# A change to a kernel

A Trainium2 kernel in raw Bass. Each change is traced through the code before it is run; then its result is given, and at the end why.

## The inputs

From the reference program:

~~~python
kernel_name = 'mk_decoder_preln_d1_seqx_r4_095a4c'
~~~

The reference program's inputs, by name, type and shape:

~~~text
x: float32 [4, 1024, 256]
ctx_1024: float32 [4, 77, 256]
L0_attn_qkv_w: float32 [768, 256]
L0_attn_qkv_b: float32 [768]
L0_attn_out_w: float32 [256, 256]
L0_attn_out_b: float32 [256]
L0_xattn_Wq: float32 [256, 256]
L0_xattn_bq: float32 [256]
L0_xattn_Wk: float32 [256, 256]
L0_xattn_bk: float32 [256]
L0_xattn_Wv: float32 [256, 256]
L0_xattn_bv: float32 [256]
L0_xattn_Wo: float32 [256, 256]
L0_xattn_bo: float32 [256]
L0_ffn_W_router: float32 [256, 8]
L0_ffn_b_router: float32 [8]
L0_ffn_W1: float32 [8, 256, 1024]
L0_ffn_b1: float32 [8, 1024]
L0_ffn_W2: float32 [8, 1024, 256]
L0_ffn_b2: float32 [8, 256]
~~~

## The kernel

This version passes the check below. Parts that the changes do not touch are left out, as marked.

~~~python
from collections import Counter
from contextlib import ExitStack
import numpy as np
import concourse.bass as bass
from concourse import mybir
F32 = mybir.dt.float32
F32R = mybir.dt.float32r
F16 = mybir.dt.float16
BF16 = mybir.dt.bfloat16
I32 = mybir.dt.int32
ALU = mybir.AluOpType
ACT = mybir.ActivationFunctionType
AX = mybir.AxisListType
P = 128
NB, S, D = 4, 1024, 256
NH, DH = 16, 16
CTX = 77
NE, FF = 8, 1024
TOPK = 2
EPS = 1e-5
NT = S // P
DC = D // P
FC = FF // P
BANK = 512
NCH = S // BANK
HG = 4
NG = NH // HG
LAST = NB * NG - 1
TOK = NB * S
NTT = TOK // P
NBLK = (TOK * TOPK) // P + NE - 1
REGION = TOK + P
NIDLE = NE - 1
NROW = NE * REGION + NIDLE * P
VW = DH + 1
CT = 32
TOKEN, CODE, SECOND, MORE = range(D, D + 4)
SENT = D + 4
NSUB = S // (2 * P)
NPART = 3
PAIRS = [(0, 0), (0, 1), (0, 2), (1, 0), (1, 1), (2, 0)]
SPECIAL = len(PAIRS) * DH
MAX_ROW = SPECIAL + 4 * NSUB
ROWS = MAX_ROW + NPART
TWO_ONES = float(np.array(0x3F803F80, np.uint32).view(np.float32))
NSET = 3
NREST = 3
NSCORE, NMAX, NBACK = 3, 2, 2
FIRST_BANKS = 4
AV_BANK = NSCORE + NMAX + NBACK
NPROB = 8
UNITS = HG * NCH * NT
LEAD = 14
PACE_DONE = (4.0, 3.6, 3.6, 5.4)
PACE_NEXT = (2.4, 2.4, 2.4, 0.0)
MOST = 12
MOST_AHEAD = 40
TAKES = {
# ... lines 59 to 70 left out
READS = {"aggr": ["stats"], "rstd": ["aggr"], "shift": ["rstd"], "norm": ["shift"], "x_high": ["x_turn"], "x_low": ["x_high"], "proj": ["x_low"], "vproj": ["x_low"], "out": ["turned"],
# ... lines 72 to 76 left out
LANES = ("stats", "aggr", "rstd", "shift", "norm", "turn", "turned")
HOP = 0.15
NX, NY, NW = 5, 2, 3
EARLY = ((NB - 1) * S * TOPK - NE * (P - 1)) // P
FINE = 22
NPARTS = 3
TABLES = ((0, EARLY), (EARLY, NBLK))
TABLE_PARTS = 6
FIRST_ALONE = 3 * UNITS // 4
WHOLE, FORE, AFT = (0, NT), (0, NT // 2), (NT // 2, NT)
EMPTIED = {"max": "maxed", "x_turn": "x_low", "max_turn": "nrow", "turn": "turned", "proj": "rest", "vproj": "values",
# ... lines 88 to 90 left out
PARTS = {"proj": (DC, 8), "vproj": (2, 9), "out": (2, 11), "cross": (2, 18), "cross_out": (2, 16), "logits": (2, 12)}
LAST_UNIT = LAST * UNITS
assert LAST_UNIT % NSCORE == 0
def score_bank(u):
    return u % NSCORE if u < LAST_UNIT else (u - LAST_UNIT) % (NSCORE + NMAX)
def read_before(u):
    if u < NSCORE or LAST_UNIT + NSCORE <= u < LAST_UNIT + NSCORE + NMAX:
        return None
    return u - NSCORE if u < LAST_UNIT + NSCORE else u - NSCORE - NMAX
class Plan:
    def __init__(self):
        self.steps = []
# ... lines 103 to 105 left out
        self.before = {}
# ... lines 107 to 109 left out
        self.after = {}
        self.open = False
        self.at = dict.fromkeys(TAKES, 0.0)
        self.made = {}
        self.emptied = {}
    def add(self, *step):
        self.take(step)
        self.counts[step[0]] += 1
        self.number[step] = self.counts[step[0]]
        self.steps.append(step)
    def kind(self, name, step):
        return (name, step[1]) if name in LANES and step[0] in LANES else name
    def ready(self, *step):
        if step[0] == "x_turn":
            return self.made.get(("norm", "pre"), 0.0) + HOP
        read = ["on" if step[1] == "on" else "norm"] if step[0] == "turn" else READS.get(step[0], [])
        return max([self.made.get(self.kind(name, step), 0.0) + HOP for name in read], default=0.0)
    def room(self):
        ring = self.rings["back"]
        return self.emptied.get((EMPTIED[ring[-NBACK][0]], *ring[-NBACK][1:]), float("inf")) if len(ring) >= NBACK else 0.0
    def take(self, step):
        for engine, kinds in TAKES.items():
            if step[0] in kinds:
                start = max(self.at[engine], self.at["pe"], self.ready(*step))
                if step[0] == "score" and read_before(self.counts["score"]) is not None:
                    start = max(start, self.emptied["exp", read_before(self.counts["score"])])
                self.fills(step)
                if step in self.place and self.emptier(*step):
                    start = max(start, self.emptied[self.emptier(*step)])
                self.at[engine] = start + kinds[step[0]]
                self.made[self.kind(step[0], step)] = self.at[engine]
                self.emptied[("exp", self.counts["exp"]) if step[0] == "exp" else step] = self.at[engine] + HOP
    @property
    def pe(self):
        return self.at["pe"]
    def fills(self, step):
        if step[0] in EMPTIED and step not in self.place and step[0:2] != ("x_turn", 0):
            ring = self.ring(step)
            self.place[step] = len(ring)
            ring.append(step)
            self.before[step] = self.holder.get(self.bank(*step))
            self.holder[self.bank(*step)] = step
    def ring(self, step):
        return self.rings["max" if step[0] == "max" else "back"]
    def parts(self, step):
        return PARTS.get(step[0], (1, 0))[0]
    def add_part(self, i, *step):
        self.open = i < self.parts(step) - 1
        if not self.open:
            self.add(*step)
        else:
            self.take(step)
            self.steps.append(("part", i, *step))
    def upto(self, *step):
        return self.number[step]
    def bank(self, *step):
        if step[0] == "max":
            return self.max_bank(step[1], self.place[step])
        if step[0:2] == ("x_turn", 0):
            return step[2] + DC * step[3]
        return NSCORE + NMAX + self.place[step] % NBACK
    def max_bank(self, G, place):
        return place % FIRST_BANKS if G == 0 else NSCORE + place % NMAX
    def emptier(self, *step):
        before = self.before.get(step)
        return (EMPTIED[before[0]], *before[1:]) if before else None
def maxima_of(G):
    if G:
        return [(hh, qt, kc) for hh in range(HG) for qt in range(NT) for kc in range(NCH)]
    halves = [(0, 0), (0, 1), (1, 0), (1, 1)]
    return [(hh, NT // 2 * q + qt, kc) for q, kc in halves for hh in range(HG) for qt in range(NT // 2)]
def pause(steps):
    for _ in range(steps):
        yield 0
def plan():
    p = Plan()
    add = p.add
    users = {"done": [None, None], "next": None}
    def in_parts(*step):
        for i in range(p.parts(step)):
            p.add_part(i, *step)
            if i < p.parts(step) - 1:
                yield PARTS[step[0]][1]
    def until(*step):
        while now["running"] and p.ready(*step) > p.pe + 0.2:
            yield 0
    def room():
        while now["running"] and p.room() > p.pe + 0.2:
            yield 0
    def slack(engine):
        if now["running"] and p.at[engine] > p.pe + 0.6:
            yield 0
    def layer_norm(which, b, tiles, at_once=None):
        for tt in range(*tiles):
            add("stats", which, b, tt)
            yield from slack("dve")
        add("aggr", which, b, tiles)
        add("rstd", which, b, tiles)
        yield from until("shift", which)
        add("shift", which, b, tiles)
        yield from until("norm", which)
        for tt in range(*(at_once or tiles)):
            add("norm", which, b, tt)
            yield from slack("act")
    def turn(which, b, tiles):
        mine = users["done"]
        for c in range(DC):
            for four in range(tiles[0] // 4, tiles[1] // 4):
                if c == 0 and mine[four]:
                    p.free["turned", which, b, c, four] = mine[four]
                yield from until("turn", which)
                yield from room()
                add("turn", which, b, c, four)
                add("turned", which, b, c, four)
                yield 6
    def x_parts(b, c, four):
        if c == 0 and users["next"]:
            p.free["x_high", b, c, four] = users["next"]
        yield from until("x_turn")
        if b:
            yield from room()
        add("x_turn", b, c, four)
        add("x_high", b, c, four)
        empty("x_low", b, c, four)
        yield 6
    def project(b, mo, a, ch):
        yield from until("proj")
        yield from room()
        yield from in_parts("proj", b, mo, a, ch)
        add("high", b, mo, a, ch)
        for kind in ("rest", "mid", "low"):
            empty(kind, b, mo, a, ch)
        yield 8
    def project_values(b, two):
        yield from room()
        yield from in_parts("vproj", b, two)
        empty("values", b, two)
        yield 9
# ... lines 248 to 295 left out
    def stage_out(b, mo):
        yield from pause(5)
        add("stage", b, mo)
        yield from pause(4)
        split.add((b, mo))
        spread_when_ready()
# ... lines 302 to 306 left out
        for which in range(2):
# ... lines 308 to 331 left out
        yield from turn("on", b, tiles)
# ... lines 333 to 407 left out
    def scatters(b):
        for tt in range(NT):
            for which in range(TOPK):
                while p.pe < p.made.get("scatter", 0.0) + 0.7:
                    yield
                add("scatter", b, tt, which)
                p.after["scatter", b, tt, which] = p.counts["exp"]
                yield
    def table(which):
        for i in range(TABLE_PARTS):
            add("table", which, i)
            yield 0
    def turn_block(n):
        add("xi_turn", n)
        add("xi_turned", n)
    def up_half(n, half):
        add("up", n, half)
        add(("hid_fore", "hid_aft")[half], n)
    def split_rows(n, half):
        add("hid_high", n, half)
        add("hid_low", n, half)
    def blocks():
# ... lines 430 to 435 left out
        for n in range(NBLK):
            if n + NW < NBLK:
                add("load", n + NW)
            if n + 1 < NBLK:
                for half in range(2):
                    up_half(n + 1, half)
                    if n + 1 >= FINE and half == 0:
                        split_rows(n + 1, 0)
                    yield
            if n + 2 < NBLK:
                turn_block(n + 2)
            if FINE <= n + NPARTS - 1 < NBLK and n + 1 > FINE:
                add("w2_low", n + NPARTS - 1)
            if FINE <= n + 1 < NBLK:
                split_rows(n + 1, 1)
            add("down", n)
            add("yo", n)
            if FINE <= n + 1 < NBLK:
                assert n == FINE - 1 or ("table", 1, TABLE_PARTS - 1) in p.number
                add("yo_weight", n + 1)
            add("added", n)
            if FINE <= n + NPARTS < NBLK:
                assert ("scatter", NB - 1, NT - 1, TOPK - 1) in p.number
                add("w2_high", n + NPARTS)
                if n + NPARTS < FINE + 2:
                    add("w2_low", n + NPARTS)
            yield
    def done_batches():
        for b in range(1, NB):
            while now["ended"] < NG * b:
                yield 0
            yield from complete(b - 1, WHOLE)
        while ("on", LAST, 0) not in p.number:
            yield 0
        yield from complete(NB - 1, FORE)
    def next_batches():
        for b in range(1, NB):
            while now["ended"] < NG * (b - 1) or p.pe < landed + 10.0:
                yield 0
            yield from prepare(b)
    def spread_when_ready():
        while now["spread"] < NB * NG:
            G = now["spread"]
            if (G >= NSET and now["ended"] <= G - NSET) or (G // NG, G % NG * HG // 8) not in split:
                return
            add("spread", G)
            now["spread"] += 1
    def row_maxima(G):
        for hh, qt, kc in maxima_of(G):
            add("max", G, hh, qt, kc)
            add("maxed", G, hh, qt, kc)
            now["maxima"] += 1
            yield
        add("nmax", G)
        placing.append(row_place(G))
    def row_place(G):
        while p.ready("max_turn") > p.pe + 0.2 or p.room() > p.pe + 0.2:
            yield
        add("max_turn", G)
        yield
        add("nrow", G)
        add("max_rows", G)
    def all_maxima():
        for G in range(1, NB * NG):
            while now["spread"] <= G:
                yield
            yield from row_maxima(G)
    def finish(G, ch):
        add("av", G, ch)
        yield
        while p.ready("av_turn") > p.pe + 0.2 or p.room() > p.pe + 0.2:
            yield
        add("av_turn", G, ch)
        yield
        add("on", G, ch)
    def step_on(parts):
        if parts and not p.open and next(parts[0], "end") == "end":
            parts.pop(0)
# ... lines 514 to 516 left out
    def empty(*step):
        if now["late"]:
            emptying.append(step)
        else:
            add(*step)
    def flush():
        for step in emptying:
            add(*step)
        emptying.clear()
    def bank_free():
        place = len(p.rings["max"])
        before = p.holder.get(p.max_bank(place // UNITS, place))
        return before is None or p.emptied["maxed", *before[1:]] <= p.pe + 0.1
# ... lines 530 to 540 left out
    landed = float("inf")
# ... lines 542 to 590 left out
    def maximum(least):
        ahead = now["maxima"] - now["unit"] - UNITS
        if ahead < least or ahead < MOST_AHEAD and bank_free():
            next(maxima, None)
# ... lines 595 to 597 left out
        def unit(ch, kt, hh):
            add("score", G, ch, kt, hh)
            add("exp", G, ch, kt, hh)
            now["unit"] += 1
            for _ in range(2):
                left = UNITS - now["maxima"] % UNITS
                maximum(LEAD - min(left // 3, 8))
            flush()
            step_on(placing)
            step_on(staging)
            step_on(scattering)
# ... lines 609 to 647 left out
    landed = p.made["scatter"] + 7.0
# ... lines 649 to 664 left out
PREFETCH = {LAST - 3: [("w2", n) for n in range(4)], LAST - 2: [("w2", n) for n in range(4, 8)],
            LAST - 1: [("b1", None), ("b2", None)]}
NWEIGHTS = sum(len(parts) for parts in PREFETCH.values())
def build(nc, t):
    p = plan()
    with ExitStack() as ctx:
# ... lines 671 to 678 left out
        sem = {n: ctx.enter_context(nc.semaphore(n)) for n in names}
        ps = ctx.enter_context(nc.psum_tensor("ps", [P, 8, BANK], F32))
        dram = lambda name, shape: nc.dram_tensor(name, shape, F32, kind="Internal").ap()
        rows_in = dram("expert_rows", [NROW, SENT])
        kspec_dram = nc.dram_tensor("key_special_rows", [NH * DH, S], BF16, kind="Internal").ap()
        qspec_dram = nc.dram_tensor("query_special_rows", [DH, S], BF16, kind="Internal").ap()
        stage = nc.dram_tensor("parts_of_rows", [2, 2, NPART, D, S], BF16, kind="Internal").ap()
        sb = lambda name, shape, dt=F32: ctx.enter_context(nc.sbuf_tensor(name, shape, dt))
        ident = sb("ident", [P, P])
        steps = sb("steps", [P, P])
# ... lines 689 to 692 left out
        row_of = sb("row_of", [P, NBLK], I32)
        with ExitStack() as stack:
            sb = lambda name, shape, dt=F32: stack.enter_context(nc.sbuf_tensor(name, shape, dt))
# ... lines 696 to 710 left out
            on = sb("on", [P, NT, D])
# ... lines 712 to 742 left out
        with ExitStack() as stack:
            sb = lambda name, shape, dt=F32: stack.enter_context(nc.sbuf_tensor(name, shape, dt))
            w2 = sb("w2", [P, NE, FC, D])
            more_than, past = (sb(n, [P, EARLY * NE]) for n in ("more_than", "past"))
# ... lines 747 to 759 left out
            landed_of = sb("landed_of", [P, NBLK], I32)
# ... lines 761 to 778 left out
        def piece(w, i):
            if i == DC:
                return w[:, :, 2 * D:3 * D]
            return w[:, :, 0:2 * D].rearrange("p c (a m n) -> p c a m n", a=2, m=DC)[:, :, :, i, :]
        NC = NB * CTX
# ... lines 784 to 789 left out
        FIRST_ROWS = 16 * (2 * len(PAIRS) + 1)
# ... lines 791 to 798 left out
        def wait_staged(e, b, mo):
            if (b, mo) == (0, 0):
                e.wait_ge(sem["first_q"], 16 * NPART * NCH)
                e.wait_ge(sem["first_k"], 16 * NPART * NCH)
            else:
                e.wait_ge(sem[f"staged{mo}"], staged_in(b, mo))
        def landed(e, n):
            e.wait_ge(sem[f"added{n % 2}"], 16 * (n // 2 + 1))
        second_layer = lambda expert, chunks: w2[:, bass.ds(expert, 1), chunks, :].rearrange("p a c f -> p (a c) f")
        block = ctx.enter_context(nc.Block())
        @block.sync
        def _(e):
            def position_rows(i):
                for hh in range(HG):
                    e.dma_start(qa[i][SPECIAL:MAX_ROW, hh, :], qspec_dram).then_inc(sem["q_specials"], 16)
            def first_layer(n):
                of = e.value_load(expert_of[0:1, n:n + 1], min_val=0, max_val=NE - 1)
                e.dma_start(w1_now[n % NW][:, :, :], t["w1"][bass.ds(of, 1)].rearrange("a (c p) f -> p (a c) f", p=P)).then_inc(sem[f"w1_in{n % NW}"], 16)
# ... lines 817 to 820 left out
            e.dma_start(bqk[:, :, :], t["bqk"]).then_inc(sem["proj_in"], 16)
            e.dma_start(bv_all[:, :], t["bv"].broadcast_to([P, D])).then_inc(sem["proj_in"], 16)
            for kind, *k in p.steps:
                if kind == "specials":
                    e.dma_start(kraw, t["c_kspec"].rearrange("(a p) n -> p a n", p=P)).then_inc(sem["special_in"], 16)
                    e.dma_start(qraw, t["c_qspec"]).then_inc(sem["special_in"], 16)
                    e.dma_start(ramp_in, t["c_ramps"].rearrange("a p n -> p a n")).then_inc(sem["special_in"], 16)
                    e.dma_start(slope_in, t["c_slopes"].broadcast_to([P, NH])).then_inc(sem["special_in"], 16)
                    e.wait_ge(sem["specials_rounded"], 2)
                    e.dma_start(kspec_dram.rearrange("(a p) n -> p a n", p=P), kround).then_inc(sem["special_out"], 16)
# ... lines 831 to 835 left out
                elif kind == "late_in":
                    e.dma_start(wo[:, :, :], t["wo"].rearrange("(c p) n -> p c n", p=P)).then_inc(sem["late_in"], 16)
                    e.dma_start(bo_all[:, :], t["bo"].broadcast_to([P, D])).then_inc(sem["late_in"], 16)
                    e.dma_start(xbo_all[:, :], t["xbo"].broadcast_to([P, D])).then_inc(sem["late_in"], 16)
                    e.dma_start(wr[:, :, :], t["wr"].rearrange("(c p) n -> p c n", p=P)).then_inc(sem["late_in"], 16)
                    e.dma_start(br_all[:, :], t["br"].broadcast_to([P, NE])).then_inc(sem["late_in"], 16)
                    e.dma_start(earlier[:, :], t["c_low"]).then_inc(sem["late_in"], 16)
                    e.dma_start(steps[:, :], t["c_first"]).then_inc(sem["late_in"], 16)
                elif kind == "route_setup":
                    e.wait_ge(sem["zeroed"], 1)
                    for n in range(NIDLE):
                        e.dma_start(rows_in[NE * REGION + n * P:NE * REGION + (n + 1) * P, :], no_rows[:, :]).then_inc(sem["idle_zeroed"], 16)
                    e.dma_start(t["out"][TOK:TOK + P, :], no_rows[:, 0:D]).then_inc(sem["idle_zeroed"], 16)
                elif kind == "spread":
                    G, = k
# ... lines 851 to 889 left out
                elif kind == "max_rows":
                    G, = k
# ... lines 892 to 898 left out
                elif kind == "prefetch" and k[0] in PREFETCH:
                    G, = k
                    for made in range(LAST - NG + 1, LAST + 1):
                        e.wait_ge(sem[f"spread{made % NSET}"], spread_in(made))
                    e.wait_ge(sem["attend"], attend_of(G, NCH - 1, NT - 1))
                    e.wait_ge(sem["vproj"], p.upto("vproj", NB - 1, NT // 2 - 1))
                    for name, n in PREFETCH[G]:
# ... lines 906 to 909 left out
                        else:
                            e.dma_start(b2_all[:, :, :].rearrange("p n f -> p (n f)"), t["b2"].broadcast_to([P, NE * D])).then_inc(sem["weights_in"], 16)
                elif kind == "zeros":
                    n, = k
# ... lines 914 to 938 left out
        def _(e):
            def down_in_parts(n, bank):
                m = n - FINE
                e.wait_ge(sem["w2_low"], m + 1)
                for c in range(FC):
                    if c % (FC // 2) == 0:
                        e.wait_ge(sem["hid_low"], 2 * m + 1 + c // (FC // 2))
                    products = ((hid_high, w2_high), (hid_high, w2_low), (hid_low, w2_high))
                    for i, (rows, weights) in enumerate(products):
                        last = e.matmul(ps[:, bank, 0:D], rows[n % 2][:, c, :], weights[n % NPARTS][:, c, :],
                                        start=(c == 0 and i == 0), stop=(c == FC - 1 and i == 2))
                last.then_inc(sem["down"], 1)
            def side_bank(*step, first=True):
                before = p.emptier(*step)
                if before and first:
                    e.wait_ge(sem[before[0]], p.upto(*before))
                return p.bank(*step)
            for kind, *k in p.steps:
# ... lines 957 to 999 left out
                elif kind == "max":
# ... lines 1001 to 1017 left out
                    if qt // 4 == kc:
                        m = e.matmul(ps[:, bank, (qt % 4) * P:(qt % 4 + 1) * P], slopes[:, g * HG + hh, :], ramps[:, 1 - qt % 2, :],
                                     start=False, stop=True, skip_group_check=True)
                    m.then_inc(sem["max"], 1)
                elif kind == "max_turn":
                    G, = k
# ... lines 1024 to 1029 left out
                        e.wait_ge(sem["on"], p.upto("on", NG * b + NG - 1, four))
# ... lines 1031 to 1201 left out
                elif kind == "down":
# ... lines 1203 to 1210 left out
                    else:
                        e.wait_ge(sem["yo"], n if n < FINE else n - 1)
                    if n >= FINE:
                        down_in_parts(n, down_bank(n))
# ... lines 1215 to 1228 left out
            def first_keys(ch):
                cols = slice(ch * BANK, (ch + 1) * BANK)
                e.wait_ge(sem["first_k"], 16 * NPART * (ch + 1))
                for j, (_, of_k) in enumerate(PAIRS):
                    e.dma_start(ka[0][DH * j:DH * (j + 1), :, cols], by_row(stage[0, 1, of_k, 0:HG * DH, cols])).then_inc(sem[("first_rows", "spread0")[ch]], 16)
# ... lines 1234 to 1377 left out
        def weigh(e, n, then, fronts=None):
            w, x = weight[n % NY], xi[n % NX]
            e.wait_ge(sem[f"slots_in{n % NX}"], 16 * (n // NX + 1))
            if n < FINE:
                then(e.scalar_tensor_tensor(out=w[:, :], in0=x[:, CODE:CODE + 1], scalar=code_of[:, n:n + 1], in1=x[:, MORE:MORE + 1],
                                            op0=ALU.is_equal, op1=ALU.mult))
            else:
                then(e.tensor_scalar(w[:, :], x[:, CODE:CODE + 1], code_of[:, n:n + 1], None, ALU.is_equal))
                then(e.tensor_tensor(w[:, :], w[:, :], x[:, MORE:MORE + 1], ALU.mult))
            if fronts:
                e.wait_ge(*fronts)
            return e.tensor_tensor(w[:, :], w[:, :], x[:, SECOND:SECOND + 1], ALU.add)
        def split_rest(e, kind, b, mo, a, ch):
            n, cols = p.upto("rest", b, mo, a, ch), slice(ch * BANK, (ch + 1) * BANK)
            if kind == "mid":
                if (a, ch) == (0, 0) and b:
                    wait_staged(e, b - 1, mo)
                e.wait_ge(sem["rest"], n)
                e.tensor_copy(split[1][a][:, mo, cols], rest_of[n % NREST][:, :]).then_inc(sem["mid"], 1)
            else:
                e.wait_ge(sem["mid"], n)
                e.tensor_tensor(split[2][a][:, mo, cols], rest_of[n % NREST][:, :], split[1][a][:, mo, cols], ALU.subtract).then_inc(sem["low"], 1)
        @block.vector
        def _(e):
            links = [0]
            def then(ins):
                links[0] += 1
                ins.then_inc(sem["chain"], 1)
                e.wait_ge(sem["chain"], links[0])
            e.memset(minus_half[:, :], -0.5)
            e.memset(ones_row[:, :], 1.0).then_inc(sem["first_set"], 1)
            for kind, *k in p.steps:
                if kind == "maxed":
                    G, hh, qt, kc = k
                    if G == 0:
                        if qt % 2:
                            e.wait_ge(sem["max"], p.upto("max", *k))
                            bank, at = p.bank("max", *k), hh * NT + qt
                            e.tensor_reduce(rmax[:, 0, at - 1:at + 1, kc], ps[:, bank - 1:bank + 1, :], AX.X, ALU.max).then_inc(sem["maxed"], 2)
                        continue
                    e.wait_ge(sem["max"], p.upto("max", *k))
                    e.tensor_reduce(rmax[:, G % 2, hh * NT + qt, kc:kc + 1], ps[:, p.bank("max", *k), :], AX.X, ALU.max).then_inc(sem["maxed"], 1)
                elif kind == "nmax":
                    G, = k
                    e.wait_ge(sem["maxed"], HG * NT * NCH * (G + 1))
                    e.tensor_reduce(nmax[:, :], rmax[:, G % 2, :, :], AX.X, ALU.max).then_inc(sem["nmax"], 1)
                elif kind == "nrow":
                    G, = k
# ... lines 1426 to 1431 left out
                    then(e.tensor_copy(nparts[:, 1, :], nrest[:, :]))
                    e.tensor_tensor(nparts[:, 2, :], nrest[:, :], nparts[:, 1, :], ALU.subtract).then_inc(sem["nrow"], 1)
                elif kind == "on":
                    G, ch = k
# ... lines 1436 to 1440 left out
                        e.wait_ge(sem["on"], p.upto("on", G, ch) - 1)
                    heads = ps[:, p.bank("av_turn", *k), :].rearrange("p (n c) -> p n c", c=CT)
                    then(e.reciprocal(rden[:, :], heads[:, :, DH]))
                    e.tensor_tensor(
                        on[:, 4 * ch:4 * ch + 4, g * HG * DH:(g + 1) * HG * DH].rearrange("p t (h d) -> p t h d", h=HG),
                        heads[:, :, 0:DH].rearrange("p (t h) d -> p t h d", h=HG),
                        rden[:, :].rearrange("p (t h) -> p t h", h=HG).unsqueeze(3).broadcast_to([P, 4, HG, DH]), ALU.mult).then_inc(sem["on"], 1)
                elif kind == "stats":
                    which, b, tt = k
# ... lines 1450 to 1467 left out
                elif kind == "shift":
# ... lines 1469 to 1472 left out
                    e.scalar_tensor_tensor(out=shift2[i][:, part], in0=mv2[i][:, part, 0], scalar=-1.0, in1=rstd2[i][:, part],
                                           op0=ALU.mult, op1=ALU.mult).then_inc(sem["shift"], 1)
                elif kind == "specials":
                    e.wait_ge(sem["special_in"], 64)
# ... lines 1477 to 1482 left out
                elif kind == "w_low":
                    i, = k
                    e.wait_ge(sem["w_high"], i + 1)
                    e.tensor_tensor(piece(wqkv_low, i), piece(wqkv, i), piece(wqkv_high, i).bitcast(F32), ALU.subtract).then_inc(sem["w_low"], 1)
                elif kind == "x_low":
                    b, c, four = k
                    e.wait_ge(sem["x_high"], p.upto("x_high", *k))
                    e.tensor_tensor(x_low_of(b, four)[:, c, :], ps[:, p.bank("x_turn", *k), :], x_high_of(b, four)[:, c, :].bitcast(F32),
                                    ALU.subtract).then_inc(sem["x_low"], 1)
                elif kind == "rest":
                    b, mo, a, ch = k
# ... lines 1494 to 1497 left out
                    e.scalar_tensor_tensor(out=rest_of[n % NREST][:, :], in0=ps[:, p.bank("proj", *k), :], scalar=bqk[:, a, mo:mo + 1],
                                           in1=split[0][a][:, mo, ch * BANK:(ch + 1) * BANK], op0=ALU.add, op1=ALU.subtract).then_inc(sem["rest"], 1)
                elif kind in ("mid", "low") and k[0:2] == [0, 0]:
                    split_rest(e, kind, *k)
# ... lines 1502 to 1515 left out
                elif kind in ("add1", "add2"):
                    b, two = k
                    made, bias_in = ("out", "bias1") if kind == "add1" else ("cross_out", "bias2")
                    if two == 0 or two == 2 and b == NB - 1:
                        e.wait_ge(sem[bias_in], p.upto(bias_in, b, NT - 1 if b < NB - 1 else 2 * two + 3))
                    e.wait_ge(sem[made], p.upto(made, *k))
                    rows = flat(xr[:, 2 * two:2 * two + 2, :])
                    e.tensor_tensor(rows, ps[:, p.bank(made, *k), :], rows, ALU.add).then_inc(sem[kind], 1)
                elif kind == "cross_max":
                    b, four = k
# ... lines 1526 to 1530 left out
                    then(e.tensor_reduce(smax[:, fours], scv, AX.X, ALU.max))
                    e.tensor_tensor(sc[:, fours, :], scv, smax[:, fours].unsqueeze(2).broadcast_to([P, 4, CTX]), ALU.subtract).then_inc(sem["cross_max"], 1)
                elif kind == "cross_norm":
                    b, tiles = k
# ... lines 1535 to 1538 left out
                    e.tensor_tensor(sc[:, part, :], sc[:, part, :], smax[:, part].unsqueeze(2).broadcast_to([P, tiles[1] - tiles[0], CTX]),
                                    ALU.mult).then_inc(sem["cross_norm"], 1)
                elif kind == "route_setup":
                    e.wait_ge(sem["late_in"], 7 * 16)
# ... lines 1543 to 1545 left out
                    e.memset(no_rows[:, CODE:SENT], 0.0)
                    e.tensor_scalar(no_rows[:, TOKEN:TOKEN + 1].bitcast(I32), steps[:, P - 1:P], float(TOK), None, ALU.add).then_inc(sem["zeroed"], 1)
                    e.tensor_scalar(pick_order[:, :], steps[:, 0:NE], -1.0 / P, float(NE), ALU.mult, ALU.add)
                    then(e.tensor_scalar(region[:, :], steps[:, 0:NE], float(REGION // P), None, ALU.mult))
                elif kind in ("logits_made", "second", "weigh", "chosen", "ranked", "slots", "rows"):
# ... lines 1551 to 1556 left out
                    def pick(which, src):
                        then(e.tensor_reduce(top[which][:, part], src[:, part, :], AX.X, ALU.max))
                        then(e.tensor_tensor(tmp[:, part, :], src[:, part, :], bc(top[which][:, part]), ALU.is_equal))
                        then(e.tensor_tensor(tmp[:, part, :], tmp[:, part, :], be(pick_order[:, :]), ALU.mult))
                        then(e.tensor_reduce(first[:, part], tmp[:, part, :], AX.X, ALU.max))
                        then(e.tensor_tensor(chosen[which][:, part, :], bc(first[:, part]), be(pick_order[:, :]), ALU.is_equal))
                    if kind == "logits_made":
# ... lines 1564 to 1569 left out
                        then(e.scalar_tensor_tensor(out=flat(rest[:, part, :]), in0=flat(chosen[0][:, part, :]), scalar=-3.0e38,
                                                    in1=flat(logits[:, part, :]), op0=ALU.mult, op1=ALU.add))
                    elif kind == "second":
                        pick(1, rest)
                    elif kind == "weigh":
                        e.tensor_tensor(wt[:, part], top[1][:, part], top[0][:, part], ALU.subtract).then_inc(sem["weigh"], 1)
                    elif kind == "chosen":
                        e.tensor_tensor(tmp[:, part, :], chosen[0][:, part, :], chosen[1][:, part, :], ALU.add).then_inc(sem["chosen"], 1)
# ... lines 1578 to 1587 left out
                    elif kind == "slots":
                        e.wait_ge(sem["ranked"], p.upto("ranked", *k))
                        then(e.tensor_tensor(place[:, part, :], place[:, part, :], be(region[:, :]), ALU.add))
                        for which in range(TOPK):
                            then(e.tensor_tensor(tmp[:, part, :], place[:, part, :], chosen[which][:, part, :], ALU.mult))
                            then(e.tensor_reduce(slotf[:, part], tmp[:, part, :], AX.X, ALU.add))
                            then(e.tensor_copy(slot[which][:, in_all], slotf[:, part]))
                    else:
                        then(e.tensor_scalar(first[:, part], wt[:, part], 1.0, None, ALU.add))
                        then(e.reciprocal(top[0][:, part], first[:, part]))
                        then(e.tensor_tensor(top[1][:, part], top[0][:, part], wt[:, part], ALU.mult))
                        e.tensor_copy(xn[:, part, CODE], code[:, part])
                        e.tensor_scalar(xn[:, part, TOKEN].bitcast(I32), steps[:, in_all], steps[:, P - 1:P], None, ALU.add)
                        e.tensor_copy(xn[:, part, SECOND], top[1][:, part])
                        e.tensor_tensor(xn[:, part, MORE], top[0][:, part], top[1][:, part], ALU.subtract).then_inc(sem["rows"], 1)
                elif kind == "ends":
                    then(e.tensor_tensor(zrow[:, :], count[:, :], region[:, :], ALU.add))
                    e.engine_nop().then_inc(sem["ends"], 1)
                elif kind == "table":
                    which, i = k
                    n0, n1 = TABLES[which]
                    N = n1 - n0
                    made = lambda ins: ins.then_inc(sem["table"], 1)
                    by_block = lambda a: a[:, 0:N * NE].rearrange("p (b n) -> p b n", n=NE)
                    by_expert = more_than[:, 0:NE * NTT].rearrange("p (n b) -> p n b", n=NE)
                    e.wait_ge(sem["table"], p.upto("table", which, i) - 1)
                    if (which, i) == (0, 0):
                        e.wait_ge(sem["vproj"], p.upto("vproj", NB - 1, NT // 2 - 1))
                    if i == 0:
                        first_of = steps[:, 1:NTT + 1] if which == 0 else steps[:, 0:NTT]
                        then(e.tensor_tensor(by_expert, count[:, :].unsqueeze(2).broadcast_to([P, NE, NTT]),
                                             first_of.unsqueeze(1).broadcast_to([P, NE, NTT]), (ALU.is_ge, ALU.is_gt)[which]))
                        if which == 0:
                            e.memset(done[:, :], 0.0)
                        made(e.tensor_reduce(nblocks[:, :], by_expert, AX.X, ALU.add))
                    elif i == 1:
                        then(e.tensor_tensor(nblocks[:, :], nblocks[:, :], done[:, 0:NE], ALU.subtract))
                        then(e.memset(end[:, 0:1], 0.0))
                        for n in range(NE - 1):
                            then(e.tensor_tensor(end[:, n + 1:n + 2], end[:, n:n + 1], nblocks[:, n:n + 1], ALU.add))
                        made(e.tensor_tensor(end[:, NE:NE + 1], end[:, NE - 1:NE], nblocks[:, NE - 1:NE], ALU.add))
                    elif i == 2:
                        then(e.tensor_scalar(row[:, 0:N], steps[:, 0:N], 1.0 / P, None, ALU.mult))
                        made(e.tensor_tensor(by_block(past), row[:, 0:N].unsqueeze(2).broadcast_to([P, N, NE]),
                                             end[:, 1:NE + 1].unsqueeze(1).broadcast_to([P, N, NE]), ALU.is_ge))
                    elif i == 3:
                        then(e.tensor_reduce(ended[:, 0:N], by_block(past), AX.X, ALU.add))
                        then(e.tensor_scalar(expert_of[:, n0:n1], ended[:, 0:N], float(NE - 1), None, ALU.min))
                        made(e.tensor_scalar(code_of[:, n0:n1], expert_of[:, n0:n1], -1.0, float(NE), ALU.mult, ALU.add))
                    elif i == 4:
                        further = more_than[:, 0:NE]
                        then(e.tensor_tensor(further, done[:, 1:NE + 1], done[:, 0:NE], ALU.subtract))
                        then(e.tensor_tensor(further, further, nblocks[:, :], ALU.subtract))
                        then(e.tensor_scalar(further, further, float(P), float(REGION), ALU.mult, ALU.add))
                        made(e.tensor_tensor(by_block(past), by_block(past), further.unsqueeze(1).broadcast_to([P, N, NE]), ALU.mult))
                    else:
                        then(e.tensor_reduce(row[:, 0:N], by_block(past), AX.X, ALU.add))
                        then(e.tensor_tensor(row[:, 0:N], row[:, 0:N], steps[:, 0:N], ALU.add))
                        then(e.tensor_scalar(ended[:, 0:1], done[:, 0:1], float(P), None, ALU.mult))
                        then(e.tensor_scalar(row_of[:, n0:n1], row[:, 0:N], ended[:, 0:1], None, ALU.add))
                        if which == 0:
                            then(e.tensor_scalar(end[:, 0:NE], end[:, 0:NE], -1.0, float(EARLY), ALU.mult, ALU.add))
                            then(e.scalar_tensor_tensor(out=done[:, 0:NE], in0=end[:, 0:NE], scalar=0.0, in1=nblocks[:, :], op0=ALU.max, op1=ALU.min))
                        else:
                            alone, idle = more_than[:, 1:NBLK], past[:, 1:NBLK]
                            then(e.tensor_tensor(alone, row_of[:, 1:NBLK], row_of[:, 0:NBLK - 1], ALU.subtract))
                            then(e.tensor_scalar(alone, alone, float(P), 16.0, ALU.not_equal, ALU.mult))
                            then(e.tensor_scalar(idle, row_of[:, 1:NBLK], float(NE * REGION), 16.0, ALU.is_ge, ALU.mult))
                            then(e.tensor_tensor(alone, alone, idle, ALU.max))
                            for odd in range(2):
                                blocks = slice(2 - odd, NBLK, 2)
                                then(e.tensor_scalar(past[:, blocks], steps[:, blocks], 1.0 / 16, -8.0 * (2 - odd), ALU.mult, ALU.add))
                                then(e.tensor_tensor(landed_of[:, blocks], past[:, blocks], more_than[:, blocks], ALU.add))
                        made(e.engine_nop())
                elif kind == "hid_aft":
                    n, = k
                    if n == 0:
                        e.wait_ge(sem["weights_in"], 16 * NWEIGHTS)
                        e.wait_ge(sem["attend"], attend_of(LAST, NCH - 1, NT - 1))
                    expert = e.value_load(expert_of[0:1, n:n + 1], min_val=0, max_val=NE - 1)
                    e.wait_ge(sem["up"], p.upto("up", n, 1))
                    if n >= 2:
                        e.wait_ge(sem["down"], n - 1)
                    for q in range(FC // 2):
                        f = FC // 2 + q
                        m = e.tensor_scalar(hidT[n % 2][:, f, :], ps[:, 2 + 2 * (n % 2), q * P:(q + 1) * P],
                                            b1[:, bass.ds(expert, 1), f], 0.0, ALU.add, ALU.max)
                    m.then_inc(sem["hid_aft"], 1)
                elif kind == "hid_low":
# ... lines 1677 to 1681 left out
                    e.tensor_tensor(hid_low[n % 2][:, chunks, :], hidT[n % 2][:, chunks, :], hid_high[n % 2][:, chunks, :].bitcast(F32),
                                    ALU.subtract).then_inc(sem["hid_low"], 1)
                elif kind == "w2_low":
                    n, = k
                    chunks = slice(0, FC)
                    expert = e.value_load(expert_of[0:1, n:n + 1], min_val=0, max_val=NE - 1)
                    e.wait_ge(sem["w2_high"], p.upto("w2_high", n))
                    e.tensor_tensor(w2_low[n % NPARTS][:, chunks, :], second_layer(expert, chunks), w2_high[n % NPARTS][:, chunks, :].bitcast(F32),
                                    ALU.subtract).then_inc(sem["w2_low"], 1)
                elif kind == "yo":
                    n, = k
                    y, w, bw = yo[n % NY], weight[n % NY], bias[n % NY]
                    if n >= NY:
                        landed(e, n - NY)
                    expert = e.value_load(expert_of[0:1, n:n + 1], min_val=0, max_val=NE - 1)
                    if n < FINE:
                        then(weigh(e, n, then))
# ... lines 1699 to 1702 left out
                    e.scalar_tensor_tensor(out=y[:, :], in0=ps[:, down_bank(n), 0:D], scalar=w[:, :], in1=bw[:, :],
                                           op0=ALU.mult, op1=ALU.add).then_inc(sem["yo"], 1)
        @block.gpsimd
        def _(e):
            links = [0]
            def then(ins):
                links[0] += 1
                ins.then_inc(sem["pool_chain"], 1)
                e.wait_ge(sem["pool_chain"], links[0])
# ... lines 1712 to 1715 left out
            for kind, *k in p.steps:
# ... lines 1717 to 1738 left out
                elif kind == "w_low_late":
                    i, = k
                    e.wait_ge(sem["w_high"], i + 1)
                    e.tensor_tensor(piece(wqkv_low, i), piece(wqkv, i), piece(wqkv_high, i).bitcast(F32), ALU.subtract).then_inc(sem["w_low_late"], 1)
                elif kind == "fetch_next":
                    b, = k
# ... lines 1745 to 1777 left out
                    if (kind, *k) in p.after:
                        e.wait_ge(sem["exp"], p.after[kind, *k])
                    e.indirect_dma_start(rows_in, bass.IndirectOffsetOnAxis(ap=slot[which][:, b * NT + tt:b * NT + tt + 1], axis=0),
                                         xn[:, tt, :], None).then_inc(sem["scattered"], 16)
                elif kind == "yo_weight":
                    n, = k
                    if n in (FINE, EARLY):
                        e.wait_ge(sem["table"], p.upto("table", n // EARLY, TABLE_PARTS - 1))
                    if n == FINE:
                        e.wait_ge(sem["yo"], n)
                    elif n >= FINE + NY:
                        e.wait_ge(sem["yo"], n - NY + 1)
                    fronts = None
                    if n > FINE:
                        if n == FINE + 1:
                            e.wait_ge(sem["table"], p.upto("table", 1, TABLE_PARTS - 1))
                        fronts = sem[f"added{n % 2}"], e.value_load(landed_of[0:1, n - 1:n], min_val=16, max_val=16 * NBLK)
                    weigh(e, n, then, fronts).then_inc(sem["yo_weight"], 1)
                elif kind == "added":
                    n, = k
                    if n == 0:
                        e.wait_ge(sem["stored"], 16 * (NB - 1))
                    elif n == EARLY:
                        e.wait_ge(sem["stored"], 16 * (NB + 1))
                        e.wait_ge(sem["idle_zeroed"], 16 * (NIDLE + 1 + NE))
                    e.wait_ge(sem["yo"], n + 1)
                    if n >= FINE:
                        landed(e, n - (1 if n == NBLK - 1 else 2))
                    elif n >= 1:
                        landed(e, n - 1)
                    e.indirect_dma_start(t["out"], bass.IndirectOffsetOnAxis(ap=xi[n % NX][:, TOKEN:TOKEN + 1].bitcast(I32), axis=0),
                                         yo[n % NY][:, :], None, compute_op=ALU.add).then_inc(sem[f"added{n % 2}"], 16)
            landed(e, NBLK - 2)
            landed(e, NBLK - 1)
def constants():
    slopes = 0.5 ** np.arange(NH)
    pos = np.arange(S)
    parts = (pos // 4 * 4, pos % 4)
    tile = pos // P
    kspec = np.zeros((NH, DH, S), np.float32)
    qspec = np.zeros((DH, S), np.float32)
    for c in range(NSUB):
        sign = np.where(tile <= 2 * c, 1.0, -1.0)
        inside = (tile // 2 == c).astype(np.float32)
        for n, part in enumerate(parts):
            kspec[:, 4 * c + n, :] = slopes[:, None] * (sign * part)[None, :]
# ... lines 1824 to 1827 left out
    first = np.tile(np.arange(P, dtype=np.float32)[None, :] * P, (P, 1))
# ... lines 1829 to 1838 left out
def kernel(**inputs):
# ... lines 1840 to 1843 left out
    qkv_b = a["L0_attn_qkv_b"].reshape(NH, 3, DH).transpose(1, 0, 2).reshape(3, D)
    row = lambda v: v.reshape(1, -1)
    col = lambda v: v.reshape(DC, P).T
    arrays = {
# ... lines 1848 to 1859 left out
    t = {k: nc.dram_tensor("in_" + k, v.shape, mybir.dt.from_np(v.dtype), kind="ExternalInput").ap()
         for k, v in arrays.items()}
    t["out"] = nc.dram_tensor("out", [TOK + P, D], F32, kind="ExternalOutput").ap()
# ... lines 1863 to 1866 left out
~~~

## The check

Each version is built for the chip and then run in the instruction-level simulator with its race detector on. The run must end, and the outputs must be finite and agree with the reference within bounds. A version can fail by a data race, a semaphore race, a deadlock, NaN or inf, wrong values, a read of memory that it has not written, or a refusal by the build. The simulator fills memory that was never written with NaN and refuses most reads of bytes that still belong to an earlier tile.

## Change 1, to the kernel above

~~~diff
--- before.py
+++ after.py
@@ -453,6 +453,8 @@
             if FINE <= n + 1 < NBLK:
                 assert n == FINE - 1 or ("table", 1, TABLE_PARTS - 1) in p.number
                 add("yo_weight", n + 1)
+            if n == NBLK - 1:
+                add("last_front")
             add("added", n)
             if FINE <= n + NPARTS < NBLK:
                 assert ("scatter", NB - 1, NT - 1, TOPK - 1) in p.number
@@ -1649,11 +1651,11 @@
                             then(e.tensor_scalar(end[:, 0:NE], end[:, 0:NE], -1.0, float(EARLY), ALU.mult, ALU.add))
                             then(e.scalar_tensor_tensor(out=done[:, 0:NE], in0=end[:, 0:NE], scalar=0.0, in1=nblocks[:, :], op0=ALU.max, op1=ALU.min))
                         else:
-                            alone, idle = more_than[:, 1:NBLK], past[:, 1:NBLK]
+                            alone, real = more_than[:, 1:NBLK], past[:, 1:NBLK]
                             then(e.tensor_tensor(alone, row_of[:, 1:NBLK], row_of[:, 0:NBLK - 1], ALU.subtract))
                             then(e.tensor_scalar(alone, alone, float(P), 16.0, ALU.not_equal, ALU.mult))
-                            then(e.tensor_scalar(idle, row_of[:, 1:NBLK], float(NE * REGION), 16.0, ALU.is_ge, ALU.mult))
-                            then(e.tensor_tensor(alone, alone, idle, ALU.max))
+                            then(e.tensor_scalar(real, row_of[:, 1:NBLK], float(NE * REGION), None, ALU.is_lt))
+                            then(e.tensor_tensor(alone, alone, real, ALU.mult))
                             for odd in range(2):
                                 blocks = slice(2 - odd, NBLK, 2)
                                 then(e.tensor_scalar(past[:, blocks], steps[:, blocks], 1.0 / 16, -8.0 * (2 - odd), ALU.mult, ALU.add))
@@ -1793,6 +1795,11 @@
                             e.wait_ge(sem["table"], p.upto("table", 1, TABLE_PARTS - 1))
                         fronts = sem[f"added{n % 2}"], e.value_load(landed_of[0:1, n - 1:n], min_val=16, max_val=16 * NBLK)
                     weigh(e, n, then, fronts).then_inc(sem["yo_weight"], 1)
+                elif kind == "last_front":
+                    e.wait_ge(sem["yo"], NBLK - 1)
+                    w = weight[(NBLK - 2) % NY]
+                    e.wait_ge(sem[f"added{NBLK % 2}"], e.value_load(landed_of[0:1, NBLK - 1:NBLK], min_val=16, max_val=16 * NBLK))
+                    e.tensor_tensor(w[:, :], w[:, :], w[:, :], ALU.max).then_inc(sem["last_front"], 1)
                 elif kind == "added":
                     n, = k
                     if n == 0:
@@ -1802,7 +1809,7 @@
                         e.wait_ge(sem["idle_zeroed"], 16 * (NIDLE + 1 + NE))
                     e.wait_ge(sem["yo"], n + 1)
                     if n >= FINE:
-                        landed(e, n - (1 if n == NBLK - 1 else 2))
+                        landed(e, n - 2)
                     elif n >= 1:
                         landed(e, n - 1)
                     e.indirect_dma_start(t["out"], bass.IndirectOffsetOnAxis(ap=xi[n % NX][:, TOKEN:TOKEN + 1].bitcast(I32), axis=0),
~~~

### Trace

1. The diff, hunk by hunk.
 - `blocks()`: adds a step `("last_front",)` before `("added", NBLK - 1)`.
 - Vector `table` 1, part 5: `idle` (16 where `row_of >= NE*REGION`, joined by `max`) becomes `real` (1 where `row_of < NE*REGION`, joined by `mult`). It touches `more_than`, `past` and `landed_of`.
 - Pool `last_front`: new waits on `yo` and `added1`, a value load of `landed_of[70]`, and an in-place `max` on `weight[69 % 2]`, incrementing `last_front`.
 - Pool `added`: the last block waits `landed(e, n - 2)` instead of `landed(e, n - 1)`.

2. Constants. `TOK` = 4096 and `NBLK` = 8192/128 + 7 = 71, so blocks are 0..70. `REGION` = 4224 and `NE*REGION` = 33792. `EARLY` = (3·1024·2 − 8·127)//128 = 5128//128 = 40. `FINE` = 22, `NY` = 2, `NX` = 5.

3. Meaning of `landed_of`. `steps[:, j]` is 128j, so `steps/16` is 8j. For even j the base is 8j − 16, and for odd j it is 8j − 8. At j = 42 the base is 320. Block 41 uses `added1`, and its full count is 16·(41//2 + 1) = 336. So a bonus of 16 means "block j−1 has landed", and a bonus of 0 means only block j−3 (39: 16·20 = 320). At j = 43 the base is 336 on `added0`, and block 42 needs 352, so the relation is the same.

4. Where that wait stands. In `blocks()` trip n, `add("yo_weight", n + 1)` precedes `add("added", n)`. `yo_weight(n+1)` waits on `added{(n+1)%2}`, the parity of n−1, for `landed_of[n]`. Thus the accumulate of block n follows the landing of n−1 exactly when its bonus is 16. For n = 70 there is no `yo_weight(71)`, which is why the earlier code waited for block 69 unconditionally.

5. Is `last_front` on the right semaphore? `NBLK % 2` = 1, and block 69 uses `added1`. `landed_of[70]` is 560 − 16 = 544 plus the bonus. Block 69's full count is 16·35 = 560, so a bonus of 16 gives the wait for 69. Both values lie inside `min_val=16, max_val=16*71`. The replacement `landed(e, 68)` waits `added0` for 16·35 = 560. For a real, same-expert block 70 this is the rule already used by blocks 22..69.

6. Does the new in-place `max` race on `weight[1]`? Block 69's weight is written by Pool and read by Vector's `yo(69)` as `scalar=w[:, :]`. `e.wait_ge(sem["yo"], NBLK - 1)` asks for 70, which is `yo(69)` finished, the last reader. Block 70 uses `weight[0]`. The operands are SBUF only, so Pool may touch them, and each core reads its own partitions. The steps writing and reading slot 1 are closed by the `yo` wait.

7. Does the plan accept the new kind? `take` finds no engine listing it in the printed logic unless `TAKES` names it; `fills` needs `EMPTIED`; `add` counts it. The semaphore name list is left out, so nothing is concluded from it. Could a cycle form? `last_front` waits `yo(69)`, whose printed slot dependency is `landed(67)`, and an already issued accumulate. Nothing needs `last_front` first, so no cycle appears.

8. `landed_of[70]` is written in `table` 1, part 5. Pool waits for that table at n = `FINE + 1` and reads later in order, so column 70 is written by then. Column 1..70 coverage is `slice(2, 71, 2)` and `slice(1, 71, 2)`. `real` occupies `past[:, 1:71]`, is consumed by the chained `mult`, and only then is `past` overwritten. Each op goes through `then`, so the Vector read-after-write is waited for.

9. Values of the new formula. The first test gives `alone` = 16 if the row did not advance by exactly 128. Real, same expert: 0·1 = 0. Real, new expert: 16·1 = 16. Both equal the old ones. Idle: anything·0 = 0, where the old code gave max(·, 16) = 16. The change affects idle blocks only, and it removes their wait on the previous block.

10. What does an idle block write? `route_setup` stores `no_rows` at `NE * REGION + n * P` for seven n, the same tile each time. Its TOKEN column is `steps[:, P - 1:P]` plus `float(TOK)`. The `rows` step builds real tokens as `steps[:, in_all]` plus the same column, so that column must be the partition number and idle tokens are 4096 + p. Every idle block therefore targets `out[4096:4224]`, the same 128 rows, through `indirect_dma_start(t["out"], ..., compute_op=ALU.add)`.

11. Is the value harmless? CODE, SECOND and MORE are 0 in these rows, and `code_of` = 8 − expert is at least 1, so the weight is 0. The additions are expected to be zeros into dummy rows, which points away from wrong values. The accesses are nevertheless read-modify-writes of the same DRAM bytes.

12. How many idle blocks exist? Used blocks are the sum of ceil(count_e/128), between 64 and 71. Eight irregular counts give about 68, hence about three idle blocks. None at all needs nearly the largest padding in every expert. At least two is overwhelmingly likely, and they sit at the end, for example 68, 69, 70.

13. Trace of the pair 69 and 70. Pool issues `added(69)`, incrementing `added1` to 560 on completion. Then `last_front` waits `yo` ≥ 70 and `added1` ≥ 544, which block 67 already met. `added(70)` waits `yo` ≥ 71 and `added0` ≥ 560 (block 68). Of landings, `yo(70)` itself waits `landed(68)` only. No wait requires block 69 to have landed.

14. Does being on one Pool queue order them? The Trainium skill's DMA page says two DMAs through the same engine are not ordered, and an accumulating DMA beside another access of the same bytes must wait on the earlier one's semaphore. So `added(69)` and `added(70)` are unordered on `out[4096:4224]`. The same holds for 68 and 69: `yo_weight(70)` waits `landed_of[69]` = 8·69 − 8 = 544 on `added0`, while block 68 needs 560.

15. Could the checker treat each scatter as the whole tensor, or as none of it? Same-expert neighbours already run unwaited in the passing kernel, so whole-tensor treatment would have refused it. Per-row addresses fit the passing version, where the `idle` term and `landed(n-1)` separated exactly these blocks.

16. Semaphore overlap: blocks n and n−2 share a semaphore, and `landed(e, n - 2)` precedes each issue, so two increments of one `added` semaphore never overlap. That suspicion closes there.

17. Weighing. The last-block logic and buffer reuse are sound. The replaced `idle` term leaves adjacent idle accumulates unordered on the dummy output rows. The forecast is a data race in DRAM, with the remaining doubt in the input's idle count and in how the detector handles indirect accumulates.

Verdict before the run: it fails with a data race (chance of passing: 12 in 100).

### Result

The version was refused by the build.

~~~text
AssertionError: tensor_tensor on nc.gpsimd: max with in0 dt.float32, in1 dt.float32 and out dt.float32 has no Pool-engine datapath: with a floating-point out the Pool engine runs only pow, or add, subtract and mult on floating-point inputs (neuron-cc: NCC_IBIR766 "the Pool engine only supports pow/add/subtract/mult for float TensorTensor", or NCC_IXCG966 / NCC_IXCG083 when in0 is a 32- or 64-bit integer); use nc.vector.tensor_tensor
  line 1870, in kernel: build(nc, t)
  line 1707, in build: @block.gpsimd
  line 1802, in _: e.tensor_tensor(w[:, :], w[:, :], w[:, :], ALU.max).then_inc(sem["last_front"], 1)
~~~

## Trying a fix

The build refuses the `ALU.max` in `last_front`: on `nc.gpsimd`, a float `tensor_tensor` may only be pow, add, subtract or mult. That added line set it off; `weigh` on Pool uses only `mult` and `add` there. After the `yo` wait no printed step reads `weight[1]` again, so `mult` serves. The refused call came before `sem["last_front"]` was looked up, and the name list is left out; `then` uses the known `pool_chain` and also waits for the write. Steps 10 and 14 found a second fault, in `real`: idle blocks lose the bonus of 16, though all add into `out[4096:4224]`. A repair has to order those accumulates. Their rows are shared, so only the idle term is restored; block 70 keeps its wait taken from `landed_of[70]`.

~~~diff
--- before.py
+++ after.py
@@ -1652,9 +1652,9 @@
                             then(e.scalar_tensor_tensor(out=done[:, 0:NE], in0=end[:, 0:NE], scalar=0.0, in1=nblocks[:, :], op0=ALU.max, op1=ALU.min))
                         else:
-                            alone, real = more_than[:, 1:NBLK], past[:, 1:NBLK]
+                            alone, idle = more_than[:, 1:NBLK], past[:, 1:NBLK]
                             then(e.tensor_tensor(alone, row_of[:, 1:NBLK], row_of[:, 0:NBLK - 1], ALU.subtract))
                             then(e.tensor_scalar(alone, alone, float(P), 16.0, ALU.not_equal, ALU.mult))
-                            then(e.tensor_scalar(real, row_of[:, 1:NBLK], float(NE * REGION), None, ALU.is_lt))
-                            then(e.tensor_tensor(alone, alone, real, ALU.mult))
+                            then(e.tensor_scalar(idle, row_of[:, 1:NBLK], float(NE * REGION), 16.0, ALU.is_ge, ALU.mult))
+                            then(e.tensor_tensor(alone, alone, idle, ALU.max))
                             for odd in range(2):
                                 blocks = slice(2 - odd, NBLK, 2)
@@ -1800,5 +1800,5 @@
                     w = weight[(NBLK - 2) % NY]
                     e.wait_ge(sem[f"added{NBLK % 2}"], e.value_load(landed_of[0:1, NBLK - 1:NBLK], min_val=16, max_val=16 * NBLK))
-                    e.tensor_tensor(w[:, :], w[:, :], w[:, :], ALU.max).then_inc(sem["last_front"], 1)
+                    then(e.tensor_tensor(w[:, :], w[:, :], w[:, :], ALU.mult))
                 elif kind == "added":
                     n, = k
~~~

Pool now runs a supported `mult` on a dead weight, and `pool_chain` needs no new name. With the idle term back, blocks 69 and 70 are ordered by `added1` reaching 560 when 70 is idle. A wait for 544 is also safe, since block 69 was issued after block 67 had landed. The risks left are how the left-out plan code treats the kind `last_front`, and how the detector judges the last pair when it is not ordered. Chance of passing: 84 in 100.

The patched version passed the check.

The run confirms that `mult` is accepted and that the whole patch passes; it was not run on a chip. The refusal is cured, and block 70 still waits by `landed_of[70]`. Given up is the freedom of idle blocks from waiting on the previous block. The three restored `idle` lines were never tested alone, so the race they answer remains a reading of the code. Replacing the `last_front` increment by `then` was also a precaution over a left-out name list, unproven as a need.

## Why change 1 failed

The rule comes from the message: for a floating-point output, Pool's `tensor_tensor` has a short list of operations, and `max` is not on it. The builder asserts this while tracing the Pool block, before any wait, count or DMA order is examined. Before the change no `last_front` step existed, so there was no such call to refuse: the last block's accumulate took a plain `landed` wait, which needs no Pool arithmetic.

The trace in hindsight. Step 6 went wrong. It asked only whether the in-place `max` races and closed legality with "The operands are SBUF only, so Pool may touch them". It checked the memory and never the pair of operation and dtype. The printed code hinted at the question: the Pool `tensor_tensor` calls shown, in `weigh` and `w_low_late`, use `ALU.mult`, `ALU.add` and `ALU.subtract`, while the other printed uses of `ALU.max` stand in the Vector block. That contrast is a reason to doubt, not a proof; the rule itself is stated by the message.

Steps 9 to 14 found a possible second fault: with `real`, adjacent idle blocks accumulate into the same output rows with no wait between them. The arithmetic holds on recount (544 against 560 for blocks 68 and 69), but the build ended first and the `real` form was never simulated. The patched version restores the idle term, so its pass does not show what the detector would have said.

Step 17 ranked this race first, although a build refusal comes before any simulation. Its "The last-block logic and buffer reuse are sound" carries the gap of step 6 forward, and the verdict names a failure that the run did not show.

To carry over. When a change adds a Pool `tensor_tensor`, check its ALU operation together with the operand dtypes, not only that the operands are in SBUF: with a float output the builder admits pow, or add, subtract and mult on float inputs, and refuses `max`.
